# A change to a kernel

A Trainium2 kernel in raw Bass. Each change is traced through the code before it is run; then its result is given, and at the end why.

## The inputs

From the reference program:

~~~python
kernel_name = 'mk_macaron_d1_jaxref_r8_df00b2'
~~~

The reference program's inputs, by name, type and shape:

~~~text
L0_attn_x: float32 [4, 512, 128]
L0_attn_Wq: float32 [128, 128]
L0_attn_Wk: float32 [128, 128]
L0_attn_Wv: float32 [128, 128]
L0_ffn_ln1_g: float32 [128]
L0_ffn_ln1_b: float32 [128]
L0_ffn_ln2_g: float32 [128]
L0_ffn_ln2_b: float32 [128]
L0_ffn_wq: float32 [128, 128]
L0_ffn_bq: float32 [128]
L0_ffn_wk: float32 [128, 128]
L0_ffn_bk: float32 [128]
L0_ffn_wv: float32 [128, 128]
L0_ffn_bv: float32 [128]
L0_ffn_wo: float32 [128, 128]
L0_ffn_bo: float32 [128]
L0_ffn_gate_w: float32 [128, 8]
L0_ffn_gate_b: float32 [8]
L0_ffn_w1: float32 [8, 128, 512]
L0_ffn_b1: float32 [8, 512]
L0_ffn_w2: float32 [8, 512, 128]
L0_ffn_b2: float32 [8, 128]
~~~

## The kernel

This version passes the check below. Parts that the changes do not touch are left out, as marked.

~~~python
from contextlib import ExitStack
import numpy as np
import concourse.bass as bass
from concourse import mybir
F32 = mybir.dt.float32
BF16 = mybir.dt.bfloat16
I32 = mybir.dt.int32
U32 = mybir.dt.uint32
ALU = mybir.AluOpType
ACT = mybir.ActivationFunctionType
AX = mybir.AxisListType
P = 128
B, T = 4, 512
TT = T // P
NT = B * TT
NH, HD = 16, 8
E, F = 8, 512
FC = F // P
EPS = 1e-5
GROUP = 4
GROUPS = NH // GROUP
PARTS = 3
Q_PART = (0, 0, 0, 1, 1, 2)
K_PART = (0, 1, 2, 0, 1, 0)
RUNS = ((0, 3), (3, 2), (5, 1))
STACK = len(Q_PART) * HD
SROWS = 2 * STACK
VW = HD + 1
TILES = NT + E - 1
TILES += TILES % 2
LDQK = 4
STORED = 2 * len(RUNS) * 16
_AT, _W = {}, 0
for _name, _n in (("ident", P), ("wq", P), ("wk", P), ("wv", P), ("wo", P), ("aq", P), ("ak", P), ("av", P),
                  ("bv", P), ("bo", P), ("causal", P), ("before", P), ("ones", P), ("gate_w", E), ("gate_b", E),
                  ("g1", 1), ("b1", 1), ("g2", 1), ("b2", 1), ("bq", 1), ("bk", 1), ("iota", E), ("tile", TILES),
                  ("place", P), ("back", NT), ("row", 1), ("slot", TILES)):
    _AT[_name] = (_W, _W + _n)
    _W += _n
PARAMS = _W
DEEP = 6
SUMS = (2, 7)
BEHIND = 3
EW = F + FC * P + FC + P
PREP_ORDER = ((("x", 0), ("x", 1), ("u", 0), ("x", 2), ("u", 1), ("x", 3), ("u", 2), ("u", 3)),
              (("x", 0), ("u", 0), ("x", 1), ("u", 1), ("x", 2), ("x", 3), ("u", 2), ("u", 3)))
NEXT = {(2, 2): 0, (3, 0): 1, (3, 2): 2, (3, 3): 3, (4, 2): 4}
PREPARED = len(NEXT)
def stat_number(layer, rows, b):
    n = layer * 4 * B + 1
    if rows in ("x", "u"):
        return n + PREP_ORDER[layer].index((rows, b))
    return n + {"ffn": 2, "attn": 3}[rows] * B + b
class Tally:
    def __init__(self, sem):
        self.sem, self.n, self.base, self.per = sem, 0, None, 0
    def add(self, ins, by=1):
        ins.then_inc(self.sem, by)
        self.n += by
        return ins
    def now(self):
        return self.n if self.base is None else self.base + self.n
    def enter(self, i, per):
        self.base, self.per, self.start = i * per, per, self.n
    def leave(self, rounds):
        assert self.n - self.start == self.per, (self.n - self.start, self.per)
        self.n = self.start + rounds * self.per
        self.base = None
def ring_entries():
    order, late = {}, 0
    def put(*key):
        order[key] = len(order)
    for k in range(2 * GROUPS):
        for u in range(8):
            if not at_end(k, u):
                for y in range(2):
                    put("max", *lookahead(k, u, y))
            if u == 3:
                put("mT", k + 1)
            if u == 4 and k:
                put("oT", k - 1)
            if u == 7 and k == GROUPS:
                put("OT", 0)
            if u == 0 and k == GROUPS + 1:
                put("wo", 0)
    for what in TAIL:
        if what == "max":
            put("max", *lookahead(k, LATE[late // 2], late % 2))
            late += 1
        elif what == "oT":
            put("oT", k)
        elif what in ("OT", "wo"):
            put(what, 1)
    return order
def lookahead(k, u, y):
    e = 2 * u + y
    return k + 2, e // TT, e % TT
LATE = (6, 7)
TAIL = ("values", "max", "values", "max", "oT", "max", "OT", "max", "wo")
def at_end(k, u):
    return k == 2 * GROUPS - 1 and u in LATE
RING = ring_entries()
PER = len(RING)
RING_BANKS = (0, 1, 7)
PRO = 16 + 1 + 16
ORDER = list(RING)
DVE_READ = {key: sum(o[0] != "mT" for o in ORDER[:r + 1]) for key, r in RING.items()}
DPER = PER - 2 * GROUPS
DPRO = PRO - 1
def program(nc, x, params, experts, out):
    with ExitStack() as ctx:
        def sb(name, shape, dt=F32):
            return ctx.enter_context(nc.sbuf_tensor(name, shape, dt))
        def sem(name):
            return ctx.enter_context(nc.semaphore(name))
        q_dram = nc.dram_tensor("q_stacks", (B, NH, STACK, T), BF16).ap()
        k_dram = nc.dram_tensor("k_stacks", (B, NH, STACK, T), BF16).ap()
        n_dram = nc.dram_tensor("expert_in", (NT * P, P), F32).ap()
        y_dram = nc.dram_tensor("expert_out", ((NT + TILES) * P, P), F32).ap()
        par = sb("par", [P, PARAMS])
        X = sb("X", [P, NT, P])
        U = sb("U", [P, NT, P])
        N = sb("N", [P, NT, P])
        Nb = sb("Nb", [P, 2, TT, P])
        Y = sb("Y", [P, NT, P])
        stats = sb("stats", [P, NT, 6])
        mv = sb("mv", [P, NT, 2])
        rstd = sb("rstd", [P, NT, 1])
        nhalf = sb("nhalf", [P, NT])
        shift = sb("shift", [P, NT])
        hT = sb("hT", [P, 2, T])
        rest = sb("rest", [P, 2, 2, T])
        parts = sb("parts", [P, 2, 2, PARTS, T], BF16)
        Vall = sb("Vall", [P, B, TT * NH * VW])
        Qs = [sb(f"Qs{i}", [P, NH, T], BF16) for i in range(2)]
        Ks = [sb(f"Ks{i}", [P, NH // 2, T], BF16) for i in range(2)]
        Vs = [sb(f"Vs{i}", [P, TT, NH, VW]) for i in range(2)]
        M = sb("M", [P, 2, TT, GROUP])
        Mr = sb("Mr", [P, TT, GROUP])
        zero = sb("zero", [P, TT, GROUP])
        Mp = sb("Mp", [P, 2, TT, PARTS, GROUP], BF16)
        MT = sb("MT", [PARTS * GROUP, 2, T], BF16)
        Pb = sb("Pb", [P, 8, 2, T])
        oS = sb("oS", [P, 2, T])
        rden = sb("rden", [P, TT, GROUP, 1])
        O = sb("O", [P, TT, P])
        OT = sb("OT", [P, T])
        tmp = sb("tmp", [P, TT, P])
        yt = sb("yt", [P, DEEP, P])
        xt = sb("xt", [P, DEEP, P])
        xT = [sb(f"xT{i}", [P, P]) for i in range(2)]
        mid = [sb(f"mid{i}", [P, FC, P]) for i in range(2)]
        identb = sb("identb", [P, P], BF16)
        onesb = sb("onesb", [PARTS, T], BF16)
        L = sb("L", [P, NT, E])
        L2 = sb("L2", [P, NT, E])
        mx = sb("mx", [P, NT, 1])
        hot = sb("hot", [P, NT, E])
        cumA = sb("cumA", [P, NT, E])
        cumB = sb("cumB", [P, NT, E])
        nt = sb("nt", [P, E])
        nti = sb("nti", [P, E], I32)
        ends = sb("ends", [P, 2, E])
        slotf = sb("slotf", [P, NT])
        tilei = sb("tilei", [P, NT], I32)
        tilef = sb("tilef", [P, NT, 1])
        placef = sb("placef", [P, NT, 1])
        isTile = sb("isTile", [P, NT, TILES], BF16)
        inTile = sb("inTile", [P, NT, 2, TILES], BF16)
        atPlace = sb("atPlace", [P, NT, P], BF16)
        toks = sb("toks", [P, TILES])
        tok_in = sb("tok_in", [P, TILES], U32)
        tok_out = sb("tok_out", [P, TILES], U32)
        owner = sb("owner", [P, TILES, E])
        ownf = sb("ownf", [P, TILES])
        owni = sb("owni", [P, TILES], I32)
        flat = Pb[:, :, :, :].rearrange("p a b t -> p (a b t)")
        W = [flat[:, i * EW:(i + 1) * EW] for i in range(DEEP)]
# ... lines 179 to 185 left out
        PS = ctx.enter_context(nc.psum_tensor("PS", [P, 8, T], F32))
        def pr(name, rows=P):
            a, b = _AT[name]
            return par[0:rows, a:b]
        S = {n: sem(n) for n in (
            "x_loaded0", "x_loaded1", "x_loaded2", "x_loaded3", "loaded", "x_stored",
# ... lines 192 to 203 left out
        def link(eng, tally, ins):
            tally.add(ins)
            eng.wait_ge(tally.sem, tally.now())
        def ring_bank(n):
            return RING_BANKS[n % 3]
        block = ctx.enter_context(nc.Block())
        @block.sync
        def _(sp):
            def load_x(b):
                sp.dma_start(X[:, b * TT:(b + 1) * TT, :],
                             x[b * T:(b + 1) * T, :].rearrange("(t p) d -> p t d", p=P)).then_inc(S[f"x_loaded{b}"], 16)
# ... lines 215 to 222 left out
            def load_stacks(i, b):
                for r in range(2):
                    for src, to in ((q_dram, Qs[i][r * STACK:(r + 1) * STACK, r::2, :]), (k_dram, Ks[i][r * STACK:(r + 1) * STACK, :, :])):
                        v = src[bass.ds(b, 1), :, :, :].rearrange("o (s r) m t -> m s (o r) t", r=2)[:, :, r, :]
                        sp.dma_start(to, v).then_inc(S[f"qk_loaded{i}"], 16)
                sp.dma_start(Vs[i][:, :, :, :].rearrange("p c h w -> p (c h w)"),
                             Vall[:, bass.ds(b, 1), :].rearrange("p o w -> p (o w)")).then_inc(S[f"v_loaded{i}"], 16)
            def load_max(n, buf, i, h0):
                sp.wait_ge(S["maxT_ready"], n)
                for p in range(PARTS):
                    sp.dma_start(Qs[i][SROWS + p:SROWS + p + 1, h0:h0 + GROUP, :],
                                 MT[p * GROUP:(p + 1) * GROUP, buf, :]).then_inc(S["max_loaded"], 16)
            def load_weights(j, i, through=None):
                e = sp.value_load(owni[0:1, bass.ds(j, 1)], min_val=0, max_val=E - 1)
                if through is not None:
                    sp.wait_ge(S["y_ready"], through)
                sp.dma_start(W[i], experts[bass.ds(e, 1), :, :].rearrange("o p w -> p (o w)")).then_inc(S[f"w_loaded{i}"], 16)
            for layer in range(2):
                for b in range(B):
                    n = layer * B + b
                    for part in range(PARTS):
                        for j, dst in ((0, q_dram), (1, k_dram)):
                            if part < 2:
                                sp.wait_ge(S[("firsts_ready", "mids_ready")[part]], 2 * n + 1 + j)
                            else:
                                sp.wait_ge(S[("q_parts", "k_parts")[j]], n + 1)
                            g, count = RUNS[part if j == 0 else PARTS - 1 - part]
                            to = dst[b, :, :, :].rearrange("h (d g) t -> (h d) g t", d=HD)[:, g:g + count, :]
                            src = parts[:, b % 2, j, Q_PART[g]:Q_PART[g] + 1, :].to_broadcast([P, count, T]) if j == 0 else \
                                parts[:, b % 2, j, 0:count, :]
                            sp.dma_start(to, src).then_inc(S[f"parts_stored{b % 2}"], 16)
                    if b == 0:
                        sp.wait_ge(S["parts_stored0"], STORED * (2 * layer + 1))
                        sp.wait_ge(S["v_read"], layer * B + 1)
                        if layer == 0:
                            sp.wait_ge(S["q_clear"], 1)
                        else:
                            sp.wait_ge(S["ring_full"], layer * (PRO + 2 * PER))
                        load_stacks(0, 0)
                for i in range(2):
# ... lines 263 to 301 left out
        def _(pool):
# ... lines 303 to 306 left out
            def inverse_deviations(layer, rows, b, shifted=False):
                t = slice(b * TT, (b + 1) * TT)
                n = stat_number(layer, rows, b)
                pool.wait_ge(S["stat_done"], n)
                if shifted:
                    step.add(nc.gpsimd.tensor_scalar(shift[:, t], mv[:, t, 0], -1.0, None, ALU.mult))
                link(pool, step, nc.gpsimd.tensor_scalar(rstd[:, t, 0], mv[:, t, 1], EPS, 1.0, ALU.add, ALU.mult))
                power = nc.gpsimd.tensor_tensor(rstd[:, t, 0], rstd[:, t, 0], nhalf[:, t], ALU.pow)
                if shifted:
                    link(pool, step, power)
                    power = nc.gpsimd.tensor_tensor(shift[:, t], shift[:, t], rstd[:, t, 0], ALU.mult)
                power.then_inc(S["rstd_ready"], 1)
            def last_part(layer, b):
                n = layer * B + b
                pool.wait_ge(S["mids_ready"], 2 * n + 2)
                nc.gpsimd.tensor_tensor(parts[:, b % 2, 1, 2, :], rest[:, b % 2, 1, :], parts[:, b % 2, 1, 1, :],
                                        ALU.subtract).then_inc(S["k_parts"], 1)
            def split_max(buf, ring_read):
                m, part = M[:, buf, :, :], Mp[:, buf, :, :, :]
                pool.wait_ge(S["ring_read"], ring_read)
                link(pool, step, nc.gpsimd.tensor_tensor(part[:, :, 0, :], m, zero[:, :, :], ALU.add))
                link(pool, step, nc.gpsimd.tensor_tensor(Mr[:, :, :], m, part[:, :, 0, :], ALU.subtract))
                link(pool, step, nc.gpsimd.tensor_tensor(part[:, :, 1, :], Mr[:, :, :], zero[:, :, :], ALU.add))
                nc.gpsimd.tensor_tensor(part[:, :, 2, :], Mr[:, :, :], part[:, :, 1, :], ALU.subtract).then_inc(S["max_split"], 1)
            def freed(layer, j):
                pool.wait_ge(S[f"y_stored{j % DEEP}"], 16 * (TILES // DEEP * layer + j // DEEP + 1))
                pool.sem_inc(S["yt_free"], 1)
            for layer in range(2):
# ... lines 335 to 343 left out
                with pool.Fori(0, 2) as it:
                    step.enter(it, 2 * GROUPS * 3)
                    for k in range(2 * GROUPS):
                        n_read = DVE_READ[("max",) + lookahead(k - 1, 7, 1)] if k else 0
                        split_max((k + 1) % 2, it * DPER + (read0 + DPRO + n_read))
                step.leave(2)
# ... lines 350 to 353 left out
                def fetch(j):
                    k = j % TILES
                    nc.gpsimd.indirect_dma_start(xt[:, j % DEEP, :], None, n_dram,
                                                 bass.IndirectOffsetOnAxis(tok_in[:, k:k + 1], 0)).then_inc(S[f"xt_loaded{j % DEEP}"], 16)
# ... lines 358 to 366 left out
                    if j >= BEHIND:
                        freed(layer, j - BEHIND)
                for j in range(TILES - BEHIND, TILES):
                    freed(layer, j)
                if layer == 0:
                    for b in range(B):
                        inverse_deviations(layer, "attn", b)
        @block.tensor
        def _(pe):
            ident = pr("ident")
            mm = nc.tensor.matmul
            pe.wait_ge(S["loaded"], 16)
            pe.wait_ge(S["setup_done"], 1)
            def stage_prep(layer):
                for b in range(B):
                    n = layer * B + b
                    pe.wait_ge(S["rows_ready"], n + 1)
                    for c in range(TT):
                        last = nc.tensor.transpose(PS[:, 2, c * P:(c + 1) * P], Nb[:, b % 2, c, :], ident)
                    last.then_inc(S["hT_filled"], 1)
                    pe.wait_ge(S["hT_ready"], n + 1)
                    if b:
                        pe.wait_ge(S["rests_ready"], 2 * n)
                    for j, w in enumerate(("wq", "wk")):
                        mm(PS[:, 3 + j, :], pr(w), hT[:, b % 2, :], start=True, stop=True).then_inc(S["qkv_filled"], 1)
                    if b:
                        pe.wait_ge(S["v_read"], n)
                    for c in range(TT):
                        last = mm(PS[:, 5, c * P:(c + 1) * P], hT[:, b % 2, c * P:(c + 1) * P], pr("wv"), start=True, stop=True)
                    last.then_inc(S["qkv_filled"], 1)
                first_maxima(layer)
                second_maxima(layer)
            def max_scores(slot_, i, h, c):
                return mm(PS[:, slot_, :], Qs[i][0:SROWS, h, c * P:(c + 1) * P], Ks[i][0:SROWS, h // 2, :],
                          start=True, stop=True)
            def max_columns(slot_, buf):
                bank = PS[0:PARTS * GROUP, slot_, :].bitcast(BF16)
                for c in range(TT):
                    last = nc.tensor.transpose(bank[:, c * P:(c + 1) * P],
                                               Mp[:, buf, c, :, :].rearrange("p a j -> p (a j)"), identb[:, :])
                return last
            def first_maxima(layer):
                read0 = layer * (DPRO + 2 * DPER)
                pe.wait_ge(S["qk_loaded0"], layer * 3 * 16 * LDQK + 16 * LDQK)
                for e in range(16):
                    if e >= 3:
                        pe.wait_ge(S["ring_read"], read0 + e - 2)
                    max_scores(ring_bank(e), 0, e // TT, e % TT).then_inc(S["ring_full"], 1)
            def second_maxima(layer):
                read0, splits = layer * (DPRO + 2 * DPER), layer * (1 + 2 * 2 * GROUPS)
                pe.wait_ge(S["ring_read"], read0 + 14)
                pe.wait_ge(S["max_split"], splits + 1)
                max_columns(ring_bank(16), 0).then_inc(S["ring_full"], 1)
                for e in range(16):
                    if e == 2:
                        pe.wait_ge(S["maxT_ready"], splits + 1)
                    else:
                        pe.wait_ge(S["ring_read"], read0 + 15 + e if e < 2 else read0 + 14 + e)
                    max_scores(ring_bank(17 + e), 0, GROUP + e // TT, e % TT).then_inc(S["ring_full"], 1)
            def stage_heads(layer):
                start = layer * (PRO + 2 * PER)
                splits = layer * (1 + 2 * 2 * GROUPS)
                read0 = layer * (DPRO + 2 * DPER)
                if layer == 0:
                    pe.wait_ge(S["k_ones"], 32)
                pe.wait_ge(S["rests_ready"], 2 * B * (layer + 1))
                pe.wait_ge(S["v_read"], B * (layer + 1))
                with pe.Fori(0, 2) as it:
                    def fill(key):
                        r = RING[key]
                        before = ORDER[r - 3]
                        if r >= 3 and before[0] == "mT":
                            pe.wait_ge(S["maxT_ready"], it * (2 * GROUPS) + (splits + 1 + before[1]))
                        else:
                            n = DVE_READ[before] if r >= 3 else 0
                            pe.wait_ge(S["ring_read"], it * DPER + (read0 + DPRO + n))
                        return ring_bank(PRO + r)
                    def max_pass(k, h, c):
                        kk = k % (2 * GROUPS)
                        s = fill(("max", k, h, c))
                        max_scores(s, kk // GROUPS, (kk % GROUPS) * GROUP + h, c).then_inc(S["ring_full"], 1)
                    def values(k, kc):
                        i, half, y = k // GROUPS, kc // 2, kc % 2
                        w = it * (8 * 2 * GROUPS) + (layer * 32 * 2 * GROUPS // 2 + 8 * k + 4 * half + 4 + 2)
                        pe.wait_ge(S["exp_done"], w)
                        for j in range(GROUP):
                            h = (k % GROUPS) * GROUP + j
                            last = mm(PS[32 * j:32 * j + VW, 6, :], Vs[i][:, kc, h, :],
                                      Pb[:, 4 * half + j, y, :], start=(kc == 0), stop=(kc == TT - 1))
                        if y == 1:
                            last.then_inc(S["pv_done"], 1)
                    def head_rows(k):
                        s = fill(("oT", k))
                        pe.wait_ge(S["o_read"], it * (2 * GROUPS) + (layer * 4 * GROUPS + k + 1))
                        for c in range(TT):
                            last = nc.tensor.transpose(PS[:, s, c * P:(c + 1) * P], oS[:, k % 2, c * P:(c + 1) * P], ident)
                        last.then_inc(S["ring_full"], 1)
                    def outputs_T(i):
                        s = fill(("OT", i))
                        pe.wait_ge(S["ring_read"], it * DPER + (read0 + DPRO + DVE_READ["oT", GROUPS * (i + 1) - 1]))
                        for c in range(TT):
                            last = nc.tensor.transpose(PS[:, s, c * P:(c + 1) * P], O[:, c, :], ident)
                        last.then_inc(S["ring_full"], 1)
                    def project(i):
                        s = fill(("wo", i))
                        pe.wait_ge(S["ring_read"], it * DPER + (read0 + DPRO + DVE_READ["OT", i]))
                        for c in range(TT):
                            last = mm(PS[:, s, c * P:(c + 1) * P], OT[:, c * P:(c + 1) * P], pr("wo"), start=True, stop=True)
                        last.then_inc(S["ring_full"], 1)
                    for k in range(2 * GROUPS):
                        i = k // GROUPS
                        if k % GROUPS == 0:
                            pe.wait_ge(S[f"v_loaded{i}"], it * 16 + (layer * (3 - i) * 16 + 16))
                        pe.wait_ge(S["max_loaded"], it * (16 * PARTS * 2 * GROUPS) + 16 * PARTS * (splits + 1 + k))
                        for u in range(8):
                            j, half = u % 4, u // 4
                            h = (k % GROUPS) * GROUP + j
                            pe.wait_ge(S["exp_done"], it * (16 * GROUPS) + (layer * 32 * GROUPS + 8 * k + u + 1))
                            for y in range(2):
                                kc = 2 * half + y
                                last = mm(PS[:, 2 + 2 * (u % 2) + y, :], Ks[i][0:SROWS + PARTS, h // 2, kc * P:(kc + 1) * P],
                                          Qs[i][0:SROWS + PARTS, h, :], start=True, stop=True)
                            last.then_inc(S["scores_full"], 1)
                            if not at_end(k, u):
                                if u == 0 and (k + 2) % GROUPS == 0:
                                    nxt = (k + 2) // GROUPS % 2
                                    pe.wait_ge(S[f"qk_loaded{nxt}"],
                                               it * (16 * LDQK) + 16 * LDQK * (layer * (3 - nxt) + 1 + (1 - nxt)))
                                for y in range(2):
                                    max_pass(*lookahead(k, u, y))
                            if u in (0, 2) and k:
                                values(k - 1, 2 + u // 2)
                            if u == 3:
                                s = fill(("mT", k + 1))
                                pe.wait_ge(S["max_split"], it * (2 * GROUPS) + (splits + 2 + k))
                                max_columns(s, (k + 1) % 2).then_inc(S["ring_full"], 1)
                            if u == 4 and k:
                                head_rows(k - 1)
                            if u in (5, 7):
                                values(k, u // 7)
                            if u == 7 and k == GROUPS:
                                outputs_T(0)
                            if u == 0 and k == GROUPS + 1:
                                project(0)
                    late = [lookahead(k, u, y) for u in LATE for y in range(2)]
                    chunks = [2, 3]
                    for what in TAIL:
                        if what == "values":
                            values(k, chunks.pop(0))
                        elif what == "max":
                            max_pass(*late.pop(0))
                        elif what == "oT":
                            head_rows(k)
                        elif what == "OT":
                            outputs_T(1)
                        else:
                            project(1)
            def logits(layer, b):
                pe.wait_ge(S["hT2_ready"], layer * B + b + 1)
                if b >= 2:
                    pe.wait_ge(S["logits_read"], layer * B + b - 1)
                for c in range(TT):
                    last = mm(PS[:, 4 + b % 2, c * E:(c + 1) * E], hT2[:, b, c * P:(c + 1) * P], pr("gate_w"), start=True, stop=True)
                last.then_inc(S["logits_full"], 1)
            def stage_routing(layer):
# ... lines 532 to 540 left out
                flat = hot[:, :, :].rearrange("p t e -> p (t e)")
                mm(PS[:, 7, 0:P], pr("before"), flat, start=True, stop=True)
                mm(PS[:, 7, P:2 * P], pr("ones"), flat, start=True, stop=True).then_inc(S["ranks_full"], 1)
                for b in range(B):
# ... lines 545 to 549 left out
            def stage_experts(layer):
                done, rounds = layer * TILES, TILES // DEEP
                turns = layer * (TILES + 1)
                def turn(i, n):
                    pe.wait_ge(S[f"xt_loaded{i}"], n)
                    nc.tensor.transpose(PS[:, i % 2, 0:P], xt[:, i, :], ident).then_inc(S["xt_full"], 1)
                turn(0, 16 * (layer * (rounds + 1) + 1))
                with pe.Fori(0, rounds) as it:
                    def result(i):
                        pe.wait_ge(S["y_ready"], it * DEEP + (done + i + 1))
                        pe.wait_ge(S["mid_ready"], it * DEEP + (done + i + 1))
                        for c in range(FC):
                            last = mm(PS[:, 4 + i % 2, 0:P], mid[i % 2][:, c, :], W[i][:, F + c * P:F + (c + 1) * P],
                                      start=(c == 0), stop=(c == FC - 1))
                        last.then_inc(S["y_full"], 1)
                    for i in range(DEEP):
                        if i < DEEP - 1:
                            turn(i + 1, it * 16 + 16 * (layer * rounds + 1))
                        else:
                            turn(0, it * 16 + 16 * (layer * (rounds + 1) + 2))
                        pe.wait_ge(S[f"w_loaded{i}"], it * 16 + (layer * rounds * 16 + 16))
# ... lines 571 to 578 left out
            def stage_attention():
                def front(b, c):
# ... lines 581 to 593 left out
                    elif c == 2:
                        mm(PS[:, 0, :], pr("ak"), hb, start=True, stop=True).then_inc(S["a_qkv_full"], 1)
                    else:
                        pe.wait_ge(S["a_qk_read"], 2 * b + 1)
                        for t in range(TT):
                            last = mm(PS[:, 1, t * P:(t + 1) * P], hb[:, t * P:(t + 1) * P], pr("av"), start=True, stop=True)
                        last.then_inc(S["a_qkv_full"], 1)
                def scores(b, c):
                    w, n = (c + 1) * P, b * TT + c
                    if c == 0:
                        pe.wait_ge(S["a_qk_read"], 2 * (b + 1))
                    if n >= 2:
                        pe.wait_ge(S["a_exp"], n - 1)
                    mm(PS[:, 3 + c % 2, 0:w], AT_q[b % 2][:, c * P:w], AT_k[b % 2][:, 0:w],
                       start=True, stop=True).then_inc(S["a_s_full"], 1)
                def turned_read(b, c):
                    if c == TT - 1:
                        pe.wait_ge(S["a_pT3_read"], b + 1)
                    else:
                        pe.wait_ge(S["a_pT_read"], (TT - 1) * b + c + 1)
                def turn(b, c):
                    pe.wait_ge(S["a_exp"], b * TT + c + 1)
                    if b * TT + c >= 2:
                        turned_read((b * TT + c - 2) // TT, (c - 2) % TT)
                    for kc in range(c + 1):
                        last = nc.tensor.transpose(PS[:, 5 + c % 2, kc * P:(kc + 1) * P], AT_p[b % 2][:, c, kc * P:(kc + 1) * P], ident)
                    last.then_inc(S["a_pT_full"], 1)
                def sums(b, c):
                    turned_read(b, c)
                    if c == 0:
                        pe.wait_ge(S["a_v_read"], b + 1)
                        if b >= 2:
                            pe.wait_ge(S["a_o_read"], b - 1)
                    for kc in range(c + 1):
                        last = mm(PS[:, SUMS[b % 2], c * P:(c + 1) * P], AT_pT[c % 2][:, kc * P:(kc + 1) * P],
                                  AT_v[b][:, kc * P:(kc + 1) * P], start=(kc == 0), stop=(kc == c))
                    if c == TT - 1:
                        last.then_inc(S["a_o_full"], 1)
                for c in range(TT):
                    front(0, c)
                for s in range(B + 1):
                    for c in range(TT):
                        if s < B:
                            scores(s, c)
                        if s:
                            turn(s - 1, c)
                        if s < B - 1:
                            front(s + 1, c)
                        if s and c:
                            sums(s - 1, c - 1)
                        elif s >= 2:
                            sums(s - 2, TT - 1)
                sums(B - 1, TT - 1)
            for layer in range(2):
                stage_prep(layer)
                stage_heads(layer)
                stage_routing(layer)
                stage_experts(layer)
                if layer == 0:
                    stage_attention()
        @block.scalar
        def _(act):
            activation = nc.scalar.activation
            act.wait_ge(S["loaded"], 16)
            activation(amx[:, 0, 0:1], pr("row"), ACT.Exp, scale=-1.0)
            act.wait_ge(S["setup_done"], 1)
            def stage_prep(layer):
                def rows(b):
                    act.wait_ge(S["rstd_ready"], stat_number(layer, "u", b))
                    if b >= 2:
                        act.wait_ge(S["hT_filled"], layer * B + b - 1)
                    for c in range(TT):
                        t = b * TT + c
                        last = activation(Nb[:, b % 2, c, :], U[:, t, :], ACT.Identity, bias=shift[:, t:t + 1], scale=rstd[:, t, :])
                    last.then_inc(S["rows_ready"], 1)
                def turned(b):
                    act.wait_ge(S["hT_filled"], layer * B + b + 1)
                    activation(hT[:, b % 2, :], PS[:, 2, :], ACT.Identity, bias=pr("b1"), scale=pr("g1")).then_inc(S["hT_ready"], 1)
                def firsts(b):
                    n = layer * B + b
                    if n >= 2:
                        act.wait_ge(S[f"parts_stored{b % 2}"], n // 2 * STORED)
                    for j, bias in ((0, "bq"), (1, "bk")):
                        act.wait_ge(S["qkv_filled"], 3 * n + 1 + j)
                        activation(parts[:, b % 2, j, 0, :], PS[:, 3 + j, :], ACT.Identity, bias=pr(bias)).then_inc(S["firsts_ready"], 1)
                def mids(b):
                    for j in range(2):
                        act.wait_ge(S["rests_ready"], 2 * (layer * B + b) + j + 1)
                        activation(parts[:, b % 2, j, 1, :], rest[:, b % 2, j, :], ACT.Copy).then_inc(S["mids_ready"], 1)
                rows(0)
                turned(0)
                rows(1)
                firsts(0)
                for b in range(1, B):
                    turned(b)
                    mids(b - 1)
                    if b < B - 1:
                        rows(b + 1)
                    firsts(b)
                mids(B - 1)
            def stage_heads(layer):
                start = layer * (PRO + 2 * PER)
                act.wait_ge(S["ring_full"], start + 17)
                activation(MT[:, 0, :], PS[0:PARTS * GROUP, ring_bank(16), :].bitcast(BF16)[:, 0:T], ACT.Copy).then_inc(S["maxT_ready"], 1)
                with act.Fori(0, 2) as it:
                    def filled(key):
                        act.wait_ge(S["ring_full"], it * PER + (start + PRO + RING[key] + 1))
                        return ring_bank(PRO + RING[key])
                    def read_heads(k):
                        act.wait_ge(S["pv_done"], it * (4 * GROUPS) + (layer * 8 * GROUPS + 2 * k + 2 + 2))
                        activation(oS[:, k % 2, :], PS[:, 6, :], ACT.Copy).then_inc(S["o_read"], 1)
                    for k in range(2 * GROUPS):
                        for u in range(8):
                            half = u // 4
                            act.wait_ge(S["scores_full"], it * (16 * GROUPS) + (layer * 32 * GROUPS + 8 * k + u + 1))
                            if u % 4 == 0:
                                act.wait_ge(S["pv_done"], it * (4 * GROUPS) + (layer * 8 * GROUPS + 2 * k + half + 1))
                            activation(Pb[:, u, :, :], PS[:, 2 + 2 * (u % 2):4 + 2 * (u % 2), :], ACT.Exp,
                                       scale=float(HD) ** -0.5).then_inc(S["exp_done"], 1)
                            if u == 2 and k:
                                read_heads(k - 1)
                            if u == 3:
                                s = filled(("mT", k + 1))
                                activation(MT[:, (k + 1) % 2, :], PS[0:PARTS * GROUP, s, :].bitcast(BF16)[:, 0:T],
                                           ACT.Copy).then_inc(S["maxT_ready"], 1)
                    read_heads(2 * GROUPS - 1)
            def stage_routing(layer):
                for b in range(B):
                    act.wait_ge(S["hT2_filled"], layer * B + b + 1)
                    activation(hT2[:, b, :], PS[:, b, :], ACT.Identity, bias=pr("b2"), scale=pr("g2")).then_inc(S["hT2_ready"], 1)
            def stage_experts(layer):
                with act.Fori(0, TILES // DEEP) as it:
                    for i in range(DEEP):
                        act.wait_ge(S["mid_full"], it * DEEP + (layer * TILES + i + 1))
                        for c in range(FC):
                            last = activation(mid[i % 2][:, c, :], PS[:, 2 + i % 2, c * P:(c + 1) * P], ACT.Relu,
                                              bias=W[i][:, 2 * F + c:2 * F + c + 1])
                        last.then_inc(S["mid_ready"], 1)
            def stage_attention():
                def front(b, c):
                    if c == 0:
                        act.wait_ge(S["a_hT_filled"], b + 1)
                        activation(hT[:, b % 2, :], PS[:, 0, :], ACT.Copy).then_inc(S["a_hT_ready"], 1)
                        return
                    act.wait_ge(S["a_qkv_full"], b * 3 + c)
                    if c == 1:
                        activation(AT_q[b % 2], PS[:, 1, :], ACT.Copy, scale=float(P) ** -0.5).then_inc(S["a_qk_read"], 1)
                    elif c == 2:
                        activation(AT_k[b % 2], PS[:, 0, :], ACT.Copy).then_inc(S["a_qk_read"], 1)
                    else:
                        activation(AT_v[b], PS[:, 1, :], ACT.Copy).then_inc(S["a_v_read"], 1)
                for c in range(TT):
                    front(0, c)
                for s in range(B + 1):
                    for c in range(TT):
                        if s < B:
                            w = (c + 1) * P
                            act.wait_ge(S["a_max"], s * TT + c + 1)
                            activation(AT_p[s % 2][:, c, 0:w], PS[:, 3 + c % 2, 0:w], ACT.Exp, bias=amx[:, s % 2, c:c + 1],
                                       accum_out=asum[:, s, c:c + 1]).then_inc(S["a_exp"], 1)
                        if s and c == TT - 1:
                            act.wait_ge(S["a_pT_full"], (s - 1) * TT + c + 1)
                            activation(AT_pT[c % 2], PS[:, 5 + c % 2, :], ACT.Copy).then_inc(S["a_pT3_read"], 1)
                        if s < B - 1:
                            front(s + 1, c)
            for layer in range(2):
                stage_prep(layer)
                stage_heads(layer)
                stage_routing(layer)
                stage_experts(layer)
                if layer == 0:
                    stage_attention()
        @block.vector
        def _(dve):
            v = nc.vector
            step = Tally(S["dve_step"])
            v.memset(PS[:, 6, :], 0.0)
            v.memset(onesb[:, :], 1.0).then_inc(S["ones_ready"], 1)
            v.memset(Vall[:, :, :].rearrange("p b (c w) -> p (b c) w", w=VW)[:, :, HD:VW], 1.0).then_inc(S["v_ones"], 1)
            def setup():
                dve.wait_ge(S["loaded"], 16)
                link(dve, step, v.tensor_copy(identb[:, :], pr("ident")))
                for name, n in (("pv_done", 2), ("exp_done", 2), ("y_ready", 2),
                                ("yt_free", DEEP), ("setup_done", 1)):
                    dve.sem_inc(S[name], n)
            def statistics(layer, rows, b, src):
                for t in range(b * TT, (b + 1) * TT):
                    step.add(v.bn_stats(stats[:, t, :], src[:, t, :]))
                dve.wait_ge(step.sem, step.now())
                for t in range(b * TT, (b + 1) * TT):
                    last = v.bn_aggr(mv[:, t, :], stats[:, t, :])
                last.then_inc(S["stat_done"], 1)
            def normalise(layer, rows, b, dst, src):
                dve.wait_ge(S["rstd_ready"], stat_number(layer, rows, b))
                for c in range(TT):
                    t = b * TT + c
                    last = v.tensor_scalar(dst[:, c, :], src[:, t, :], mv[:, t, 0:1], rstd[:, t, :], ALU.subtract, ALU.mult)
                return last
            def prep_statistics(layer, i):
                rows, b = PREP_ORDER[layer][i]
                if rows == "x":
                    if layer == 0:
                        dve.wait_ge(S[f"x_loaded{b}"], 16)
                    statistics(layer, "x", b, X)
                else:
                    link(dve, step, normalise(layer, "x", b, U[:, b * TT:(b + 1) * TT, :], X))
                    statistics(layer, "u", b, U)
            def stage_prep(layer):
                def rests(b):
                    n = layer * B + b
                    for j, bias in ((0, "bq"), (1, "bk")):
                        dve.wait_ge(S["firsts_ready"], 2 * n + j + 1)
                        v.scalar_tensor_tensor(rest[:, b % 2, j, :], PS[:, 3 + j, :], pr(bias), parts[:, b % 2, j, 0, :],
                                               ALU.add, ALU.subtract).then_inc(S["rests_ready"], 1)
                    dve.wait_ge(S["qkv_filled"], 3 * n + 3)
                    Vb = Vall[:, b, :].rearrange("p (c h w) -> p c h w", h=NH, w=VW)
                    v.tensor_tensor(Vb[:, :, :, 0:HD], PS[:, 5, :].rearrange("p (c h d) -> p c h d", c=TT, d=HD),
                                    pr("bv").rearrange("p (h d) -> p h d", d=HD).unsqueeze(1).to_broadcast([P, TT, NH, HD]),
                                    ALU.add).then_inc(S["v_read"], 1)
                def thirds(b):
                    n = layer * B + b
                    dve.wait_ge(S["mids_ready"], 2 * n + 1)
                    v.tensor_tensor(parts[:, b % 2, 0, 2, :], rest[:, b % 2, 0, :], parts[:, b % 2, 0, 1, :],
                                    ALU.subtract).then_inc(S["q_parts"], 1)
                for i in range(2 * B):
                    if layer == 0 or i >= PREPARED:
                        prep_statistics(layer, i)
                    if layer == 0 and i == 3:
                        setup()
                if layer == 0:
                    dve.wait_ge(S["v_ones"], 1)
                for b in range(B):
                    if b == B - 1:
                        first_maxima(layer)
                    rests(b)
                    thirds(b)
                second_maxima(layer)
            def row_max(slot_, buf, h, c):
                v.tensor_reduce(M[:, buf, c, h:h + 1], PS[:, slot_, :], AX.X, ALU.max, negate=True).then_inc(S["ring_read"], 1)
            def first_maxima(layer):
                for e in range(16):
                    dve.wait_ge(S["ring_full"], layer * (PRO + 2 * PER) + e + 1)
                    row_max(ring_bank(e), 0, e // TT, e % TT)
            def second_maxima(layer):
                for e in range(16):
                    dve.wait_ge(S["ring_full"], layer * (PRO + 2 * PER) + 17 + e + 1)
                    row_max(ring_bank(17 + e), 1, e // TT, e % TT)
            def stage_heads(layer):
                start = layer * (PRO + 2 * PER)
                read0 = layer * (DPRO + 2 * DPER)
                with dve.Fori(0, 2) as it:
                    step.enter(it, 2 * GROUPS + 2)
                    def filled(key):
                        dve.wait_ge(S["ring_full"], it * PER + (start + PRO + RING[key] + 1))
                        return ring_bank(PRO + RING[key])
                    def max_pass(k, h, c):
                        row_max(filled(("max", k, h, c)), k % 2, h, c)
                    def normalise_heads(k):
                        s = filled(("oT", k))
                        bank = PS[:, s, :].rearrange("p (c j w) -> p c j w", c=TT, j=GROUP)
                        link(dve, step, v.reciprocal(rden[:, :, :, :], bank[:, :, :, HD:HD + 1]))
                        h0 = (k % GROUPS) * GROUP * HD
                        v.tensor_tensor(O[:, :, h0:h0 + GROUP * HD].rearrange("p c (j d) -> p c j d", d=HD),
                                        bank[:, :, :, 0:HD], rden[:, :, :, :].to_broadcast([P, TT, GROUP, HD]),
                                        ALU.mult).then_inc(S["ring_read"], 1)
                    def outputs_T(i):
                        s = filled(("OT", i))
                        v.tensor_copy(OT[:, :], PS[:, s, :]).then_inc(S["ring_read"], 1)
                    def project(i):
                        s = filled(("wo", i))
                        Ub = U[:, bass.ds((it * 2 + i) * TT, TT), :]
                        bo = pr("bo").unsqueeze(1).to_broadcast([P, TT, P])
                        v.tensor_tensor(tmp[:, :, :], PS[:, s, :].rearrange("p (c d) -> p c d", d=P), bo, ALU.add)\
                            .then_inc(S["ring_read"], 1)
                        dve.wait_ge(S["ring_read"], it * DPER + (read0 + DPRO + DVE_READ["wo", i]))
                        link(dve, step, v.tensor_tensor(Ub, Ub, tmp[:, :, :], ALU.add))
                    for k in range(2 * GROUPS):
                        for u in range(8):
                            if not at_end(k, u):
                                for y in range(2):
                                    max_pass(*lookahead(k, u, y))
                            if u == 4 and k:
                                normalise_heads(k - 1)
                            if u == 7 and k == GROUPS:
                                outputs_T(0)
                            if u == 0 and k == GROUPS + 1:
                                project(0)
                    late = [lookahead(k, u, y) for u in LATE for y in range(2)]
                    for what in TAIL:
                        if what == "max":
                            max_pass(*late.pop(0))
                        elif what == "oT":
                            normalise_heads(k)
                        elif what == "OT":
                            outputs_T(1)
                        elif what == "wo":
                            project(1)
                step.leave(2)
            def stage_routing(layer):
                dve.wait_ge(S["ring_read"], (layer + 1) * (DPRO + 2 * DPER))
                def rows(b):
                    normalise(layer, "ffn", b, N[:, b * TT:(b + 1) * TT, :], U).then_inc(S["n_ready"], 1)
                def choose(b):
                    t = slice(b * TT, (b + 1) * TT)
                    gb = pr("gate_b").unsqueeze(1).to_broadcast([P, TT, E])
                    io = pr("iota").unsqueeze(1).to_broadcast([P, TT, E])
                    dve.wait_ge(S["logits_full"], layer * B + b + 1)
                    link(dve, step, v.tensor_tensor(L[:, t, :], PS[:, 4 + b % 2, 0:TT * E].rearrange("p (t e) -> p t e", e=E), gb, ALU.add))
                    dve.sem_inc(S["logits_read"], 1)
                    link(dve, step, v.tensor_reduce(mx[:, t, 0], L[:, t, :], AX.X, ALU.max))
                    link(dve, step, v.tensor_tensor(L2[:, t, :], L[:, t, :], mx[:, t, :].to_broadcast([P, TT, E]), ALU.is_equal))
                    link(dve, step, v.tensor_tensor(L[:, t, :], L2[:, t, :], io, ALU.mult))
                    link(dve, step, v.tensor_reduce(mx[:, t, 0], L[:, t, :], AX.X, ALU.min))
                    return v.tensor_tensor(hot[:, t, :], io, mx[:, t, :].to_broadcast([P, TT, E]), ALU.is_equal)
                statistics(layer, "ffn", 0, U)
                for b in range(B):
                    if b < B - 1:
                        statistics(layer, "ffn", b + 1, U)
                    rows(b)
                for b in range(B):
                    last = choose(b)
                last.then_inc(S["hot_ready"], 1)
                dve.wait_ge(S["ranks_full"], layer + 1)
                tot = PS[:, 7, P:2 * P].rearrange("p (t e) -> p t e", e=E)
# ... lines 918 to 967 left out
                def turned(i, n):
                    dve.wait_ge(S["xt_full"], n)
                    v.tensor_scalar(xT[i % 2][:, :], PS[:, i % 2, 0:P], pr("g2"), pr("b2"), ALU.mult, ALU.add).then_inc(S["xT_ready"], 1)
# ... lines 971 to 973 left out
                    def result(i):
                        dve.wait_ge(S["yt_free"], it * DEEP + (done + i + 1))
                        dve.wait_ge(S["y_full"], it * DEEP + (done + i + 1))
                        v.tensor_tensor(yt[:, i, :], PS[:, 4 + i % 2, 0:P], W[i][:, 2 * F + FC:EW], ALU.add).then_inc(S["y_ready"], 1)
# ... lines 978 to 982 left out
            def add_half(dst, src):
                return v.scalar_tensor_tensor(dst.rearrange("p t d -> p (t d)"), src.rearrange("p t d -> p (t d)"), 0.5,
                                              dst.rearrange("p t d -> p (t d)"), ALU.mult, ALU.add)
            def finish_ffn(layer, b):
                dve.wait_ge(S[f"y_loaded{b}"], 16 * (layer + 1))
                t = slice(b * TT, (b + 1) * TT)
                add_half(X[:, t, :], Y[:, t, :]).then_inc(S["ffn_done"], 1)
            def stage_attention():
                def updated(b):
                    finish_ffn(0, b)
                    dve.wait_ge(S["ffn_done"], b + 1)
                    statistics(0, "attn", b, X)
                def rows(b):
                    if b >= 2:
                        dve.wait_ge(S["a_hT_filled"], b - 1)
                    normalise(0, "attn", b, Nb[:, b % 2, :, :], X).then_inc(S["a_rows"], 1)
                def maxima(b, c):
                    w = (c + 1) * P
                    dve.wait_ge(S["a_s_full"], b * TT + c + 1)
                    bank = PS[:, 3 + c % 2, :]
                    link(dve, step, v.tensor_tensor(bank[:, w - P:w], bank[:, w - P:w], pr("causal"), ALU.add))
                    v.tensor_reduce(amx[:, b % 2, c:c + 1], bank[:, 0:w], AX.X, ALU.max, negate=True).then_inc(S["a_max"], 1)
                def turned(b, c):
                    w = (c + 1) * P
                    dve.wait_ge(S["a_pT_full"], b * TT + c + 1)
                    v.tensor_copy(AT_pT[c % 2][:, 0:w], PS[:, 5 + c % 2, 0:w]).then_inc(S["a_pT_read"], 1)
                def add_up(b):
                    dve.wait_ge(S["a_o_full"], b + 1)
                    t = slice(b * TT, (b + 1) * TT)
                    link(dve, step, v.reciprocal(arec[:, :, 0], asum[:, b, :]))
                    v.tensor_tensor(tmp[:, :, :], PS[:, SUMS[b % 2], :].rearrange("p (c d) -> p c d", d=P),
                                    arec[:, :, :].to_broadcast([P, TT, P]), ALU.mult).then_inc(S["a_o_read"], 1)
                    dve.wait_ge(S["a_o_read"], b + 1)
                    link(dve, step, v.tensor_tensor(X[:, t, :], X[:, t, :], tmp[:, :, :], ALU.add))
# ... lines 1017 to 1044 left out
def kernel(**inputs):
# ... lines 1046 to 1058 left out
    cols["ident"] = (i == j).astype(np.float32)
    cols["before"] = (i < j).astype(np.float32)
    cols["ones"] = np.ones((P, P), np.float32)
    cols["causal"] = np.where(j <= i, 0.0, -3e38).astype(np.float32)
# ... lines 1063 to 1077 left out
    aps = [nc.dram_tensor(n, v.shape, F32, kind="ExternalInput").ap() for n, v in arrays.items()]
    out = nc.dram_tensor("out", (B * T, P), F32, kind="ExternalOutput").ap()
    program(nc, *aps, out)
    r = run(nc, [arrays], core_ids=[0])
    return r.results[0]["out"].reshape(B, T, P)
~~~

## The check

Each version is built for the chip and then run in the instruction-level simulator with its race detector on. The run must end, and the outputs must be finite and agree with the reference within bounds. A version can fail by a data race, a semaphore race, a deadlock, NaN or inf, wrong values, a read of memory that it has not written, or a refusal by the build. The simulator fills memory that was never written with NaN and refuses most reads of bytes that still belong to an earlier tile.

## Change 1, to the kernel above

~~~diff
--- before.py
+++ after.py
@@ -95,7 +95,7 @@
 def lookahead(k, u, y):
     e = 2 * u + y
     return k + 2, e // TT, e % TT
-LATE = (6, 7)
+LATE = (5, 7)
 TAIL = ("values", "max", "values", "max", "oT", "max", "OT", "max", "wo")
 def at_end(k, u):
     return k == 2 * GROUPS - 1 and u in LATE
@@ -438,7 +438,7 @@
                         if r >= 3 and before[0] == "mT":
                             pe.wait_ge(S["maxT_ready"], it * (2 * GROUPS) + (splits + 1 + before[1]))
                         else:
-                            n = DVE_READ[before] if r >= 3 else 0
+                            n = DVE_READ[before] if r >= 3 else r - 2
                             pe.wait_ge(S["ring_read"], it * DPER + (read0 + DPRO + n))
                         return ring_bank(PRO + r)
                     def max_pass(k, h, c):
~~~

### Trace

1. The diff, in order.
 - Hunk 1: `LATE` goes from (6, 7) to (5, 7). It feeds `at_end`, `ring_entries`, and the `late` lists on PE and DVE. It touches the order of ring entries in `RING`, `ORDER` and `DVE_READ`, the PSUM banks 0, 1, 7, and the counters `ring_full` and `ring_read`.
 - Hunk 2: in `fill`, for r < 3, the wait offset goes from 0 to r - 2. It touches `ring_read` and the three ring banks at the start of each trip of PE's `Fori`.

2. Hunk 1, entries. At k=7, u=5 and u=7 are now skipped and u=6 stays in the body, putting (9,3,0) and (9,3,1). The tail takes `lookahead(7,5,0/1)` = (9,2,2), (9,2,3), then `lookahead(7,7,0/1)` = (9,3,2), (9,3,3). Each key appears once.
 Total: 128 max, 8 mT, 8 oT, 2 OT, 2 wo, so `PER` = 148 and `DPER` = 140, as before.

3. Do PE and DVE still walk the same order? PE's body runs `if not at_end(k, u)` followed by `max_pass(*lookahead(k, u, y))`, and DVE's body does likewise. Both build `late = [lookahead(k, u, y) for u in LATE for y in range(2)]` and walk `TAIL`. `ring_entries` uses `LATE[late // 2], late % 2`, the same sequence. All three agree, so counts and banks match between filler and reader.

4. Does the pool's split see complete maxima? It waits `DVE_READ[("max",) + lookahead(k - 1, 7, 1)]`. The largest is k=7, key (8,3,3), put at k=6, where `at_end` is false. Group 9 (M buffer 1) is split at k=0 of the next trip, under `it * DPER + (read0 + DPRO)`, i.e. all 140 reads of the trip. The reordering inside group 9 is covered.

5. Does moving u=6's maxima before `values(7, 1)` block anything? DVE reads them in ring order without waiting for values; ring waits point three entries back. No cycle appears. The operands, Qs[0] and Ks[0], were awaited at k=6, u=0 by `qk_loaded{nxt}`. SP's loop body is partly left out and is not guessed at.

6. Hunk 2, trip it=0, layer 0. `PRO` = 33, `DPRO` = 32, `read0` = 0. Entries 30, 31, 32 of the prologue sit in `ring_bank` indices 0, 1, 2. r=0 uses `ring_bank(33)`, index 0, last held by entry 30. The prologue has one undrained-by-DVE entry (16, mT), so entry 30 is DVE read number 30. The new wait is 32 + 0 - 2 = 30: exact. r=1 waits 31 for entry 31, and r=2 waits 32 for entry 32. Trip 0 is safe.

7. Trip it=1. Does the bank cycle carry on across the trip? The returned bank is `ring_bank(PRO + r)`, with no `it * PER` in it. 148 mod 3 = 1, so the cycle restarts out of step. The tail is r=141 max, 142 max, 143 oT, 144 max, 145 OT(1), 146 max, 147 wo(1).
 - 147 mod 3 = 0: wo(1) is in index 0, PSUM bank 0.
 - 145 is in index 1, bank 1; 146 is in index 2, bank 7.
 r=0 of trip 1 uses bank 0, the bank of wo(1), whose DVE read is number 32 + 140 = 172. The new wait is 140 + 32 - 2 = 170, which is only OT(1)'s read. r=1 waits 171 for OT(1) (170), and r=2 waits 172 for entry 146 (171); those two are covered.

8. Does something else order PE's r=0 matmul after DVE's read of wo(1)? `project(1)` on PE already waited for `DVE_READ["OT", 1]` = 138, value 170, before writing wo(1). So the new r=0 wait is met when wo(1) is issued. Between them PE waits:
 - `v_loaded0`: its SP-side wait is in omitted lines;
 - `max_loaded` at 48 * 9: rests on mT(8), filled at k=7, u=3;
 - `exp_done` at 65: ACT's exps, which wait on scores and `pv_done`.
 None of the printed ones follows DVE's `v.tensor_tensor(tmp[:, :, :], PS[:, s, :]...)`. `Fori` here is per engine, with no printed barrier.

9. Consequence. DVE must still reduce entry 146 and then read bank 0 over 512 columns, while PE needs only two score matmuls before `max_scores` writes bank 0 with `start=True`. The Trainium skill's PSUM page says a TensorE write and a VectorE read of one bank and quadrant at once collide without arbitration. The same gap recurs in layer 1.

10. Forecast. `LATE` closes as consistent. The shortened wait leaves a PE write to bank 0 unordered with DVE's read of wo(1) at the start of trip 1. The detector should report that first; wrong residual rows would be only a later effect. No semaphore count or deadlock fault was found.

Verdict before the run: it fails with a data race (chance of passing: 4 in 100).

### Result

The version failed with a data race.

~~~text
PsumBankConflict: PSUM bank conflict (core 0): DVE READ(PS) and the earlier PE WRITE(PS) both use PSUM bank 0, partitions 0-31, and nothing orders them: the earlier instruction is PE instruction #543 and engine DVE is only synchronized with PE instructions through #540.
Prior Instruction I-2004 :  PE Matmult wait:S[ring_read]>=R[PE_tmp_2001] out=[dt.float32@PS_set:[[4096, 128], [1, 512]]] in=[dt.bfloat16@Ks0_set+2048:[[4096, 96], [1, 512]], dt.bfloat16@Qs0_set+4096:[[8192, 96], [1, 128]]] start_tensor_calc=True stop_tensor_calc=True tile_size=(128, 128) tile_position=(0, 0)  update:S[ring_full]++1
Current Instruction I-6993 : DVE TensorTensor wait:S[ring_full]>=R[DVE_tmp_6990] out=[dt.float32@tmp_set:[[512, 128], [1, 512]]] in=[dt.float32@PS_set:[[4096, 128], [1, 512]], dt.float32@par_set+1152:[[1887, 128], [0, 4], [1, 128]]] op=AluOpType.add  update:S[ring_read]++1
~~~

## Trying a fix

Steps 7 and 8 found it: PE #543 is trip 1's r=0 `max_scores` (Ks0, Qs0, bank 0), and the DVE TensorTensor writing `tmp` is wo(1)'s read, number 172, while the wait asks only 170. Trip 1 needs offset 0 at r=0; r - 2 fits trip 0 alone.

~~~diff
--- before.py
+++ after.py
@@ -440,5 +440,6 @@
                         else:
                             n = DVE_READ[before] if r >= 3 else r - 2
-                            pe.wait_ge(S["ring_read"], it * DPER + (read0 + DPRO + n))
+                            per = DPER if r >= 3 else DPER + 2 - r
+                            pe.wait_ge(S["ring_read"], it * per + (read0 + DPRO + n))
                         return ring_bank(PRO + r)
                     def max_pass(k, h, c):
~~~

In trip 0 the first three fills still wait for reads 30, 31 and 32. In trip 1 all three wait for 172, which includes wo(1), and layer 1 only adds `read0`. DVE reaches 172 without any trip 1 fill, so no deadlock follows. The new LATE order agrees on all engines. What remains is a small risk from left-out waits or from the two extra register products. Chance of passing: 91 in 100.

The patched version passed the check.

The run confirms that the message is gone and no other fault shows; the patched version was not run on a chip. The patch cures the fault. It gives up the shortened wait in trip 1 of each layer and keeps it in trip 0, with `LATE` as changed. "r - 2 fits trip 0 alone" holds for r=0 only: at r=1 and r=2, trip 1 needs 170 and 171, which step 7's 171 and 172 cover.

## Why change 1 failed

The deciding rule is that a bank is refilled only after its last read. It follows from the code and the message. Before the change, offset 0 made PE wait for 172 at the head of trip 1, which covered the last reads of all three banks. The PSUM page of the Trainium skill says that a TensorE write and a VectorE read colliding raise an error and mostly give wrong data, so a chip would be exposed too (not run).

The trace in hindsight. The forecast was right. Step 7 decided it, with 148 mod 3 = 1 and the wait of 170 against read 172; step 8 showed that `project(1)` had already consumed 170. The message fits step 9: DVE is synchronized through #540, likely the last `wo(1)` matmul, then come two score matmuls and #543. Step 5 left SP's loop unseen, and step 8 left the SP side of `v_loaded0` unseen; the message settles that nothing there orders the pair. The recurrence in layer 1 follows from the same arithmetic; the failing run stopped before showing it. The patched version restores 172 in trip 1 of both layers and passed.

To carry over. When a wait at the head of a repeated loop is shortened to rely on a ring of buffers, check whether the number of entries per trip is a multiple of the ring size, and compare each first refill's wait with the read number of that bank's actual last user in the previous trip, not only with the prologue's.
